# A change to a kernel

A Trainium2 kernel in Tile for eight cores. Each change is traced through the code before it is run; then its result is given, and at the end why.

## The inputs

From the reference program:

~~~python
kernel_name = 'mk_prb_d1_jaxref_r8_b8db9f'
~~~

The reference program's inputs, by name, type and shape, before any split over the cores:

~~~text
L0_attn_x: bfloat16 [4, 512, 256]
L0_attn_Wq: bfloat16 [256, 256]
L0_attn_Wk: bfloat16 [256, 16]
L0_attn_Wv: bfloat16 [256, 16]
L0_attn_Wo: bfloat16 [256, 256]
L0_attn_bo: bfloat16 [256]
L0_ffn_router_w: bfloat16 [256, 64]
L0_ffn_router_bias: bfloat16 [64]
L0_ffn_wg: bfloat16 [64, 256, 64]
L0_ffn_wu: bfloat16 [64, 256, 64]
L0_ffn_wd: bfloat16 [64, 64, 256]
L0_ffn_swg: bfloat16 [2, 256, 256]
L0_ffn_swu: bfloat16 [2, 256, 256]
L0_ffn_swd: bfloat16 [2, 256, 256]
~~~

## The kernel

This version passes the check below.

~~~python
from contextlib import ExitStack
import numpy as np
import ml_dtypes
import concourse.bass as bass
import concourse.tile as tile
from concourse import mybir
from concourse.libnrt import (
    PhysicalAddress,
    get_dma_mask_from_physical,
    logical_to_physical_core_id,
)
F32 = mybir.dt.float32
BF16 = mybir.dt.bfloat16
ALU = mybir.AluOpType
ACTF = mybir.ActivationFunctionType
AX = mybir.AxisListType
BF = ml_dtypes.bfloat16
def input_shard_spec():
    return {
        "L0_attn_x": (("core_a", "core_b"), None, None),
        "L0_attn_Wq": (None, "hbm"),
        "L0_attn_Wo": ("hbm", None),
        "L0_ffn_wg": ("hbm", None, None),
        "L0_ffn_wu": ("hbm", None, None),
        "L0_ffn_wd": ("hbm", None, None),
        "L0_ffn_swg": ("hbm", None, None),
        "L0_ffn_swu": ("hbm", None, None),
        "L0_ffn_swd": ("hbm", None, None),
    }
def _constants():
    ident = np.eye(128, dtype=np.float32)
    q = np.arange(128)[:, None] % 64
    sel = (np.arange(64)[None, :] > q).astype(np.float32)
    kk = np.arange(128)[:, None]
    j = np.arange(64)[None, :]
    mask_t = np.where((kk > j) & (kk <= j + 64), 3e38, 0.0)
    before = np.zeros((128, 64), np.float32)
    before[17::32] = -1e9
    packed = np.concatenate([ident, sel, mask_t, before], axis=1).astype(BF)
    inv = np.exp(-np.log(np.float32(10000.0)) * (np.arange(0, 8, 2, dtype=np.float32) / 8)).astype(np.float32)
    pos = np.arange(512, dtype=np.float32)
    th = (pos[:, None] * inv[None, :]).astype(np.float64)
    c, s = np.cos(th), np.sin(th)
    tab = np.concatenate([c, c, np.ones((512, 8)), -s, s], axis=1).astype(np.float32)
    tab = tab.reshape(4, 128, 24).transpose(1, 0, 2).copy()
    return packed, tab
def kernel(tc: tile.TileContext, ins: dict, outs: list) -> None:
    nc = tc.nc
    x, Wq, Wk, Wv, Wo, bo = (ins["L0_attn_" + n] for n in ("x", "Wq", "Wk", "Wv", "Wo", "bo"))
    rw, rb, wg, wu, wd, swg, swu, swd = (
        ins["L0_ffn_" + n]
        for n in ("router_w", "router_bias", "wg", "wu", "wd", "swg", "swu", "swd")
    )
    out = outs[0]
    packed_np, tab_np = _constants()
    packed_d = nc.inline_tensor(packed_np, name="packed_c")
    tab_d = nc.inline_tensor(tab_np, name="rope_c")
    with (
        ExitStack() as ctx,
        tc.sbuf_pool(name="main", bufs=1) as mp,
        tc.sbuf_pool(name="ffn", bufs=3) as fp,
        tc.psum_pool(name="psf", bufs=4) as psf,
        tc.psum_pool(name="psa", bufs=4) as psa,
    ):
        def T(shape, dt, name):
            return mp.tile(shape, dt, name=name)
        E = mybir.EngineType
        ctx.enter_context(tc.manual_schedule(engines={E.PE, E.Activation, E.DVE, E.Pool}))
        mine = bass.ds((nc.vector.partition_id() % 2) * 32, 32)
        zero = T([128, 128], BF16, "zero")
        nc.gpsimd.memset(zero[:], 0.0)
        xs = T([128, 4, 256], BF16, "xs")
        consts = T([128, 320], BF16, "consts")
        wqk = T([128, 2, 144], BF16, "wqk")
        def load_x(eng, h):
            eng.dma_start(
                xs[:, 2 * h : 2 * h + 2, :],
                x[0, h * 256 : h * 256 + 256].rearrange("(i p) d -> p i d", p=128),
            )
        load_x(nc.sync, 0)
        nc.scalar.dma_start(consts[:], packed_d[:])
        load_x(nc.sync, 1)
        nc.scalar.dma_start(wqk[:, :, 0:128], Wq.rearrange("(p k) c -> p k c", k=2))
        nc.gpsimd.dma_start(wqk[:, :, 128:144], Wk.rearrange("(p k) c -> p k c", k=2))
        tab = T([128, 4, 24], F32, "tab")
        nc.gpsimd.dma_start(tab[:], tab_d[:])
        ident = consts[:, 0:128]
        sel = consts[:, 128:192].bitcast(mybir.dt.uint16)
        maskt = consts[:, 192:256]
        before = consts[:, 256:320]
        wr = T([128, 2, 64], BF16, "wr")
        nc.sync.dma_start(wr[:], rw.rearrange("(p k) e -> p k e", k=2))
        wv = T([128, 2, 16], BF16, "wv")
        nc.sync.dma_start(wv[:], Wv.rearrange("(p k) c -> p k c", k=2))
        rbt = T([128, 64], BF16, "rbt")
        nc.sync.dma_start(rbt[:], rb[:].partition_broadcast(128))
        me = nc.sync.partition_id()
        swg_s = T([128, 2, 256], BF16, "swg_s")
        swu_s = T([128, 2, 256], BF16, "swu_s")
        swd_s = T([128, 2, 256], BF16, "swd_s")
        wu_s = [T([128, 2, 16, 64], BF16, f"wu_s{a}") for a in range(2)]
        wg_s = [T([128, 2, 16, 64], BF16, f"wg_s{a}") for a in range(2)]
        wd_s = [T([128, 8, 256], BF16, f"wd_s{a}") for a in range(2)]
        wo_s = T([128, 256], BF16, "wo_s")
        bo_b = T([128, 256], BF16, "bo_b")
        nc.sync.dma_start(swu_s[:], swu[0].rearrange("(p k) h -> p k h", k=2))
        def load_up(dst, src, a):
            for k in range(2):
                nc.sync.dma_start(
                    dst[a][:, k, :, :],
                    src[a * 16 : a * 16 + 16].rearrange("e (p k) f -> k p e f", k=2)[k],
                )
        load_up(wu_s, wu, 0)
        load_up(wu_s, wu, 1)
        nc.sync.dma_start(bo_b[:], bo[:].partition_broadcast(128))
        nc.sync.dma_start(swg_s[:], swg[0].rearrange("(p k) h -> p k h", k=2))
        load_up(wg_s, wg, 0)
        load_up(wg_s, wg, 1)
        nc.sync.dma_start(wo_s[:], Wo[:, :])
        nc.sync.dma_start(swd_s[:], swd[0].rearrange("(s p) d -> p s d", p=128))
        for a in range(2):
            nc.sync.dma_start(
                wd_s[a][:],
                wd[a * 16 : a * 16 + 16].rearrange("e (fi t) d -> (e fi) t d", fi=8),
            )
        xnT = T([128, 2, 576], BF16, "xnT")
        qpad = T([128, 4, 8, 32], BF16, "qpad")
        kpad = T([128, 4, 4, 32], BF16, "kpad")
        mpad = T([128, 8, 4, 32], BF16, "mpad")
        kT = T([128, 576], BF16, "kT")
        vsb = T([128, 8, 20], BF16, "vsb")
        ones = T([128, 128], BF16, "ones")
        mhalf = T([128, 2], F32, "mhalf")
        warm = T([128, 2], F32, "warm")
        ra = [T([128, 2, 9, 16], F32, f"ra{ip}") for ip in range(2)]
        rbm = [T([128, 2, 9, 16], F32, f"rbm{ip}") for ip in range(2)]
        nc.gpsimd.memset(mhalf[:], -0.5)
        nc.scalar.activation(warm[:], mhalf[:], ACTF.Exp)
        nc.gpsimd.memset(ones[:], 1.0)
        nc.gpsimd.memset(xnT[:, :, 0:64], 0.0)
        nc.gpsimd.memset(vsb[:, :, 16:17], 1.0)
        nc.gpsimd.memset(qpad[:].bitcast(F32), 0.0)
        nc.gpsimd.memset(qpad[:, :, :, 17:18], 1.0)
        for ip in range(2):
            nc.gpsimd.memset(rbm[ip][:, :, :, 8:16], 0.0)
        nc.gpsimd.tensor_copy(kT[:, 0:64], before)
        nc.vector.memset(mpad[:], 0.0)
        nc.vector.memset(kpad[:], 0.0)
        nc.vector.memset(kpad[:, :, :, 16:17], 4.0)
        hot = psf.tile([128, 4, 128], F32, name="hot", tag="f")
        for _ in range(5):
            nc.tensor.matmul(
                hot[:], zero[:], zero[:].unsqueeze(1).to_broadcast([128, 4, 128]), start=True, stop=True
            )
        st = T([128, 4, 6], F32, "st")
        mv = T([128, 4, 2], F32, "mv")
        rstd = T([128, 4], F32, "rstd")
        nmr = T([128, 4], F32, "nmr")
        vpe = T([128, 4], F32, "vpe")
        negm = T([128, 4], F32, "negm")
        xn = T([128, 4, 256], BF16, "xn")
        xT = T([128, 2, 512], BF16, "xT")
        pcm = psa.tile([128, 144], F32, name="pcm", tag="sc")
        plg = psa.tile([128, 448], F32, name="plg", tag="sc")
        pv = plg[:, 320:448].rearrange("p (b d) -> p b d", d=16)
        plg = plg[:, 0:320].rearrange("p (i e) -> p i e", e=64)
        wqc = T([128, 2, 144], BF16, "wqc")
        wq_h = wqc[:].rearrange("p k (h d) -> p k h d", d=16)
        tabr = T([128, 4, 24], F32, "tabr")
        cT = [T([128, 512], BF16, f"cT{a}") for a in range(2)]
        pqs_ = []
        def turn(src, dst, off, ip):
            pt = psf.tile([128, 2, 2, 128], BF16, name="ptx", tag="f")
            for ii in range(2):
                for k in range(2):
                    nc.tensor.transpose(
                        pt[:, k, ii, :],
                        src[:, ip * 2 + ii, :].rearrange("p (d k) -> p k d", k=2)[:, k, :],
                        ident,
                    )
            nc.scalar.copy(
                dst[:, :, off + ip * 256 : off + 256 + ip * 256], pt[:].rearrange("p k i t -> p k (i t)")
            )
        def proj(ip):
            pq = psa.tile([128, 2, 216], F32, name="pq", tag="sc")
            pqs_.append(pq)
            for ii in range(2):
                i = ip * 2 + ii
                for k in range(2):
                    xk = xT[:, k, i * 128 : 128 + i * 128]
                    nc.tensor.matmul(
                        pq[:, ii, 0:144], xk, wqc[:, k, :],
                        start=ii + k == 0, stop=k == 1, skip_group_check=True,
                    )
                    nc.tensor.matmul(
                        pq[:, ii, 144:216].rearrange("p (h s d) -> p h s d", s=2, d=4),
                        xk,
                        wq_h[:, k, :, 0:8].rearrange("p h (s d) -> p h s d", s=2)[:, :, ::-1, :],
                        start=False, stop=k == 1, skip_group_check=True,
                    )
        def stats(h):
            hs = slice(2 * h, 2 * h + 2)
            for i in (2 * h, 2 * h + 1):
                nc.vector.bn_stats(st[:, i, :], xs[:, i, :])
            for i in (2 * h, 2 * h + 1):
                nc.vector.bn_aggr(mv[:, i, :], st[:, i, :])
            nc.vector.tensor_scalar(vpe[:, hs], mv[:, hs, 1], 1e-5, None, ALU.add)
            nc.gpsimd.tensor_tensor(rstd[:, hs], vpe[:, hs], mhalf[:], ALU.pow)
            nc.vector.tensor_scalar(negm[:, hs], mv[:, hs, 0], -1.0, None, ALU.mult)
            return nc.gpsimd.tensor_tensor(nmr[:, hs], negm[:, hs], rstd[:, hs], ALU.mult)
        def norm(i):
            nc.vector.tensor_scalar(
                xn[:, i, :], xs[:, i, :], mv[:, i, 0:1], rstd[:, i : i + 1], ALU.subtract, ALU.mult
            )
        def rope_scale(ip):
            il = slice(ip * 2, ip * 2 + 2)
            nc.vector.tensor_tensor(
                tabr[:, il, :], tab[:, il, :], rstd[:, il].unsqueeze(2).to_broadcast([128, 2, 24]), ALU.mult
            )
        def rope(ip):
            il = slice(ip * 2, ip * 2 + 2)
            pqa = pqs_[ip][:, :, 0:144].rearrange("p i (h d) -> p i h d", d=16)
            pqs = pqs_[ip][:, :, 144:216].rearrange("p i (h d) -> p i h d", d=8)
            nc.vector.tensor_tensor(
                ra[ip][:], pqa, tabr[:, il, 0:16].unsqueeze(2).to_broadcast([128, 2, 9, 16]), ALU.mult
            )
            nc.vector.tensor_tensor(
                rbm[ip][:, :, :, 0:8], pqs, tabr[:, il, 16:24].unsqueeze(2).to_broadcast([128, 2, 9, 8]), ALU.mult
            )
        def rope_add(ip):
            il = slice(ip * 2, ip * 2 + 2)
            nc.gpsimd.tensor_tensor(
                kpad[:, il, :, 0:16],
                ra[ip][:, :, 8:9, :].to_broadcast([128, 2, 4, 16]),
                rbm[ip][:, :, 8:9, :].to_broadcast([128, 2, 4, 16]),
                ALU.add,
            )
            nc.vector.tensor_tensor(
                qpad[:, il, :, 0:16], ra[ip][:, :, 0:8, :], rbm[ip][:, :, 0:8, :], ALU.add
            )
        def lhs(ws, sh, t, k):
            if t < 2:
                return sh[:, k, t * 128 : (t + 1) * 128]
            a, tt = divmod(t - 2, 8)
            return ws[a][:, k, :, :].rearrange("p e (fi t) -> p (e fi) t", fi=8)[:, :, tt]
        uT = [T([128, 512], BF16, f"uT{t}") for t in range(18)]
        hT = [T([128, 512], BF16, f"hT{t}") for t in range(18)]
        def up(t, cols=(0, 512), ks=(0, 1), pu=None, pool=None):
            if pu is None:
                pu = (pool or psf).tile([128, 512], F32, name="pu", tag="sc" if pool else "f")
            for k in ks:
                nc.tensor.matmul(
                    pu[:, cols[0] : cols[1]],
                    lhs(wu_s, swu_s, t, k), xnT[:, k, 64 + cols[0] : 64 + cols[1]],
                    start=k == 0, stop=k == 1,
                )
            return pu
        late = (7, 9, 11, 13, 15)
        def evac(t, pu):
            if t in late:
                nc.vector.tensor_tensor(uT[t][:], pu[:], cT[(t - 2) // 8][:], ALU.mult)
                return
            nc.scalar.copy(uT[t][:], pu[:])
        def weigh(t):
            nc.gpsimd.tensor_tensor(uT[t][:], uT[t][:], cT[(t - 2) // 8][:], ALU.mult)
        turn(xs, xT, 0, 0)
        stats(0)
        turn(xs, xT, 0, 1)
        for k in range(2):
            nc.tensor.matmul(pcm[:], ones[:], wqk[:, k, :], start=k == 0, stop=k == 1)
        for k in range(2):
            nc.tensor.matmul(plg[:, 4, :], ones[:], wr[:, k, :], start=k == 0, stop=k == 1)
        for i in range(4):
            for k in range(2):
                nc.tensor.matmul(
                    plg[:, i, :], xT[:, k, i * 128 : (i + 1) * 128], wr[:, k, :], start=k == 0, stop=k == 1
                )
        stats(1)
        norm(0)
        nc.scalar.activation(xn[:, 1, :], xs[:, 1, :], ACTF.Identity, bias=nmr[:, 1:2], scale=rstd[:, 1:2])
        lgs = T([128, 5, 64], F32, "lgs")
        nc.scalar.copy(lgs[:], plg)
        turn(xn, xnT, 64, 0)
        nc.vector.scalar_tensor_tensor(
            wqc[:], pcm[:].unsqueeze(1).to_broadcast([128, 2, 144]), -1.0 / 256.0, wqk[:], ALU.mult, ALU.add
        )
        rope_scale(0)
        norm(2)
        norm(3)
        rope_scale(1)
        proj(0)
        turn(xn, xnT, 64, 1)
        proj(1)
        S4 = [128, 4, 64]
        lg = T(S4, F32, "lg")
        lb = T(S4, F32, "lb")
        m8 = T([128, 4, 8], F32, "m8")
        nlmax = T([128, 4], F32, "nlmax")
        ex = T(S4, F32, "ex")
        den = T([128, 4], F32, "den")
        cdup = T([128, 4, 2, 16, 8], BF16, "cdup")
        nc.gpsimd.tensor_tensor(
            lb[:], lgs[:, 4:5, :].to_broadcast(S4), nmr[:].unsqueeze(2).to_broadcast(S4), ALU.mult
        )
        rope(0)
        rope_add(0)
        nc.gpsimd.tensor_tensor(lg[:], lgs[:, 0:4, :], rstd[:].unsqueeze(2).to_broadcast(S4), ALU.mult)
        rope(1)
        pus = [up(t, (0, 256)) for t in range(2)]
        qT1 = [T([128, 4, 128], BF16, f"qT1{h}") for h in range(2)]
        qT2 = [T([128, 4, 128], BF16, f"qT2{h}") for h in range(2)]
        def qh(i, j):
            return qpad[:, i, 4 * j : 4 * j + 4, :].rearrange("p h d -> p (h d)")
        def turn_q(hf):
            pool, tag = ((psa, "sc"), (psf, "f"))[hf]
            pt = pool.tile([128, 6, 128], BF16, name="ptq", tag=tag)
            for ii in range(2):
                nc.tensor.transpose(
                    pt[:, 4 + ii, :], kpad[:, hf * 2 + ii, :, :].rearrange("p r d -> p (r d)"), ident
                )
            for ii in range(2):
                for j in range(2):
                    nc.tensor.transpose(
                        pt[:, 2 * ii : 2 * ii + 2, j * 64 : j * 64 + 64], qh(hf * 2 + ii, j), ident
                    )
            dst = kT[:, 64 + hf * 256 : 320 + hf * 256]
            src = pt[:, 4:6, :].rearrange("p i t -> p (i t)")
            if hf == 0:
                nc.vector.tensor_scalar(dst, src, 0.25, None, ALU.mult)
                nc.vector.tensor_copy(qT1[hf][:], pt[:, 0:4, :])
            else:
                nc.scalar.mul(dst, src, 0.25)
                nc.scalar.copy(qT1[hf][:], pt[:, 0:4, :])
        def router_max():
            nc.vector.tensor_reduce(nlmax[:], lg[:], axis=AX.X, op=ALU.max, negate=True)
        def router_exp():
            nc.scalar.activation(ex[:], lg[:], ACTF.Exp)
        def router_top():
            for i in range(4):
                nc.vector.max(m8[:, i, :], lb[:, i, :])
            for i in range(4):
                nc.vector.scalar_tensor_tensor(
                    ex[:, i, :], lb[:, i, :], m8[:, i, 3:4], ex[:, i, :], ALU.is_ge, ALU.mult,
                    accum_out=den[:, i : i + 1],
                )
            nc.vector.reciprocal(den[:], den[:])
        def router_dup(tiles):
            for i in tiles:
                nc.vector.tensor_scalar(
                    cdup[:, i, :, :, :].rearrange("p a e f -> p (a e) f"),
                    ex[:, i, mine].unsqueeze(2).to_broadcast([128, 32, 8]),
                    den[:, i : i + 1], None, ALU.mult,
                )
        ptc_ = [None, None]
        def router_transpose(a):
            pt = ptc_[a] = psa.tile([128, 512], BF16, name="ptc", tag="sc")
            for i in range(4):
                nc.tensor.transpose(
                    pt[:, i * 128 : (i + 1) * 128],
                    cdup[:, i, a, :, :].rearrange("p e f -> p (e f)"),
                    ident,
                )
        def router_copy(a):
            nc.vector.tensor_copy(cT[a][:], ptc_[a][:])
        PT = [T([128, 4, 4, 128], BF16, f"PT{hf}") for hf in range(2)]
        asb = T([128, 8, 4, 16], BF16, "asb")
        aT = T([128, 512], BF16, "aT")
        ps_ = {}
        pst_ = {}
        def score(hf, gp):
            ps = ps_[hf, gp] = [psa.tile([128, 4, 128], F32, name="ps", tag="sc") for _ in range(2)]
            for bi in range(4):
                b = hf * 4 + bi
                for g in (gp, gp + 1):
                    nc.tensor.matmul(
                        ps[g - gp][:, bi, :],
                        qT1[hf][32 * g : 32 * g + 32, bi, :],
                        kT[32 * g : 32 * g + 32, b * 64 : b * 64 + 128],
                        start=True, stop=True,
                    )
        def merge(hf, gp):
            ps = ps_[hf, gp]
            for g in (gp, gp + 1):
                nc.vector.copy_predicated(
                    ps[g - gp][:, :, 64:128],
                    sel.unsqueeze(1).to_broadcast([128, 4, 64]),
                    ps[g - gp][:, :, 0:64],
                )
        def reduce(hf, gp):
            ps = ps_[hf, gp]
            for g in (gp, gp + 1):
                nc.vector.tensor_reduce(
                    mpad[:, hf * 4 : hf * 4 + 4, g, 16], ps[g - gp][:, :, 64:128],
                    axis=AX.X, op=ALU.max, negate=True,
                )
        ptm_ = [None, None]
        def fold_max(hf):
            pool, tag = ((psf, "f"), (psa, "sc"))[hf]
            pt = ptm_[hf] = pool.tile([128, 4, 128], BF16, name="ptm", tag=tag)
            for bi in range(4):
                nc.tensor.transpose(
                    pt[:, bi, :], mpad[:, hf * 4 + bi, :, :].rearrange("p g d -> p (g d)"), ident
                )
        def fold_add(hf):
            nc.vector.tensor_tensor(qT2[hf][:], ptm_[hf][:], qT1[hf][:], ALU.add)
        def probs_mm(hf, gp):
            ps = pst_[hf, gp] = [psa.tile([128, 4, 128], F32, name="pst", tag="sc") for _ in range(2)]
            for bi in range(4):
                b = hf * 4 + bi
                for g in (gp, gp + 1):
                    nc.tensor.matmul(
                        ps[g - gp][:, bi, :],
                        kT[32 * g : 32 * g + 32, b * 64 : b * 64 + 128],
                        qT2[hf][32 * g : 32 * g + 32, bi, :],
                        start=True, stop=True,
                    )
        def probs_exp(hf, gp):
            ps = pst_[hf, gp]
            for g in (gp, gp + 1):
                nc.scalar.activation(PT[hf][:, g, :, :], ps[g - gp][:], ACTF.Exp)
        def window(hf, gp):
            pr = PT[hf][:, gp : gp + 2, :, :].rearrange("p g b (j q) -> p (g b j) q", j=2)
            nc.vector.tensor_tensor(
                pr, pr, maskt.unsqueeze(1).to_broadcast([128, 16, 64]), ALU.min
            )
        po_ = [None, None]
        def attend(hf):
            po = po_[hf] = psa.tile([128, 4, 4, 17], F32, name="po", tag="sc")
            for bi in range(4):
                b = hf * 4 + bi
                for g in range(4):
                    nc.tensor.matmul(
                        po[:, bi, g, :], PT[hf][:, g, bi, :], vsb[:, b, 0:17], start=True, stop=True
                    )
        def attend_norm(hf):
            po = po_[hf]
            rec = T([128, 4, 4], F32, f"rec{hf}")
            nc.vector.reciprocal(rec[:], po[:, :, :, 16])
            nc.vector.tensor_tensor(
                asb[:, hf * 4 : hf * 4 + 4, :, :],
                po[:, :, :, 0:16],
                rec[:].unsqueeze(3).to_broadcast([128, 4, 4, 16]),
                ALU.mult,
            )
        pa_ = [None, None]
        def attend_turn(hf):
            pa = pa_[hf] = psa.tile([128, 4, 64], F32, name="pa", tag="sc")
            for bi in range(4):
                for j in range(2):
                    nc.tensor.matmul(
                        pa[64 * j : 64 * j + 64, bi, :],
                        asb[:, hf * 4 + bi, :, :].rearrange("p g d -> p (g d)"),
                        ident[:, 64 * j : 64 * j + 64],
                        start=True, stop=True,
                    )
        def attend_copy(hf):
            nc.scalar.copy(aT[:, hf * 256 : hf * 256 + 256], pa_[hf][:].rearrange("p b q -> p (b q)"))
        xh = T([128, 4, 256], F32, "xh")
        recv = [T([128, 8, 256], BF16, f"recv{i}") for i in range(4)]
        pgs = {}
        def gate(t, ks=(0, 1)):
            if 0 in ks:
                pool, tag = (psa, "sc") if t in (4, 5) else (psf, "f")
                pgs[t] = pool.tile([128, 512], F32, name="pg", tag=tag)
            for k in ks:
                nc.tensor.matmul(
                    pgs[t][:], lhs(wg_s, swg_s, t, k), xnT[:, k, 64:576], start=k == 0, stop=k == 1
                )
        def ups(*ts):
            for t in ts:
                evac(t, up(t))
        def values(bs):
            for b in bs:
                for k in range(2):
                    nc.tensor.matmul(
                        pv[:, b, :], xnT[:, k, b * 64 : b * 64 + 128], wv[:, k, :], start=k == 0, stop=k == 1
                    )
        values(range(4))
        turn_q(0)
        rope_add(1)
        nc.gpsimd.tensor_tensor(lg[:], lg[:], lb[:], ALU.add)
        nc.gpsimd.tensor_tensor(lb[:], lg[:], rbt[:].unsqueeze(1).to_broadcast(S4), ALU.add)
        for t in range(2):
            up(t, (256, 512), pu=pus[t])
        values(range(4, 8))
        nc.scalar.copy(vsb[:, :, 0:16], pv)
        evac(0, pus[0])
        evac(1, pus[1])
        def half(t):
            return up(t, ks=(0,))
        def rest(t, pu):
            evac(t, up(t, ks=(1,), pu=pu))
        pu2 = up(2)
        score(0, 0)
        score(0, 2)
        router_max()
        merge(0, 0)
        reduce(0, 0)
        turn_q(1)
        evac(2, pu2)
        nc.gpsimd.tensor_tensor(lg[:], lg[:], nlmax[:].unsqueeze(2).to_broadcast(S4), ALU.add)
        for i in range(2):
            nc.gpsimd.memset(recv[i][:, :, :].bitcast(F32), 0.0)
        merge(0, 2)
        reduce(0, 2)
        ups(3, 4)
        score(1, 0)
        merge(1, 0)
        ups(5)
        router_exp()
        ups(6)
        fold_max(0)
        fold_add(0)
        reduce(1, 0)
        router_top()
        ups(8)
        pu10 = half(10)
        probs_mm(0, 0)
        probs_exp(0, 0)
        rest(10, pu10)
        pu12 = up(12)
        probs_mm(0, 2)
        score(1, 2)
        merge(1, 2)
        reduce(1, 2)
        probs_exp(0, 2)
        evac(12, pu12)
        ups(14, 16, 17)
        for i in range(2, 4):
            nc.gpsimd.memset(recv[i][:, :, :].bitcast(F32), 0.0)
        for i in range(4):
            nc.gpsimd.tensor_tensor(xh[:, i, :], xs[:, i, :], bo_b[:], ALU.add)
        gate(0)
        fold_max(1)
        router_dup((0, 1))
        fold_add(1)
        router_dup((2, 3))
        gate(1)
        probs_mm(1, 0)
        probs_mm(1, 2)
        probs_exp(1, 0)
        probs_exp(1, 2)
        window(0, 0)
        window(0, 2)
        gate(2)
        gate(3, ks=(0,))
        router_transpose(0)
        gate(3, ks=(1,))
        router_transpose(1)
        router_copy(0)
        router_copy(1)
        for t in (2, 3, 4, 5, 6, 8, 10, 12, 14, 16, 17):
            weigh(t)
        attend(0)
        attend_norm(0)
        window(1, 0)
        window(1, 2)
        gate(4)
        gate(5)
        attend_turn(0)
        outv = out.rearrange("c (i p) d -> i p c d", p=128)
        recv = [recv0[:] for recv0 in recv]
        pieces = [(0, 0, 256), (1, 0, 256), (2, 0, 256), (3, 0, 128), (3, 128, 256)]
        with tc.collective(
            replica_groups=[list(range(8))],
            shared_outs=recv,
            sems=5,
        ) as cc:
            pos = {}
            def down(n, t):
                i, lo, hi = pieces[n]
                if t == 0:
                    pos[n] = psa.tile([128, 256], F32, name=f"pout{n}", tag="sc")
                w = swd_s[:, t, lo:hi] if t < 2 else wd_s[(t - 2) // 8][:, (t - 2) % 8, lo:hi]
                nc.tensor.matmul(
                    pos[n][:, lo:hi], hT[t][:, i * 128 : i * 128 + 128], w, start=t == 0, stop=False
                )
            def project(n):
                i, lo, hi = pieces[n]
                nc.tensor.matmul(
                    pos[n][:, lo:hi], aT[:, i * 128 : i * 128 + 128], wo_s[:, lo:hi], start=False, stop=True
                )
                nc.vector.scalar_tensor_tensor(
                    recv[i][:, 0, lo:hi], xh[:, i, lo:hi], 0.5, pos[n][:, lo:hi], ALU.mult, ALU.add
                )
            def exchange(first, ns):
                for arm in tc.SwitchCoreId([mybir.EngineType.Pool], n=128):
                    rank = arm.logical % 8
                    if rank == 0:
                        if first:
                            cc.wait_entry_barrier(synchronizes=[recv[3][:, 1:8, :]])
                        inc = 0
                        for r in range(1, 8):
                            src = logical_to_physical_core_id(arm.logical + r, arm.node_id_4)
                            inc += bin(get_dma_mask_from_physical(src, arm.pa.phys)).count("1")
                        for n in ns:
                            i, lo, hi = pieces[n]
                            cc.wait_inc(cc.sems[n], inc, acquire=[recv[i][:, 1:8, lo:hi]])
                    else:
                        dst = logical_to_physical_core_id(arm.logical - rank, arm.node_id_4)
                        pa = PhysicalAddress.from_phys(dst, node_id=arm.node_id_4)
                        for n in ns:
                            i, lo, hi = pieces[n]
                            cc.remote_dma(
                                recv[i][:, rank, lo:hi],
                                recv[i][:, 0, lo:hi],
                                remote_sem=cc.sems[n],
                                pid=pa.pnc,
                                routing_id=pa.rid,
                                dma_engine_mask=get_dma_mask_from_physical(arm.pa.phys, dst),
                            )
            fins = [T([128, 4, 256], BF16, f"fin{i}") for i in range(4)]
            def finish(n):
                i, lo, hi = pieces[n]
                r2 = recv[i].rearrange("p (c s) d -> p c s d", s=2)
                nc.vector.tensor_tensor(
                    fins[i][:, :, lo:hi], r2[:, :, 0, lo:hi], r2[:, :, 1, lo:hi], ALU.add
                )
                if hi == 256:
                    with tc.If(me == 0):
                        nc.sync.dma_start(outv[i], fins[i][:])
            def hidden(t):
                sg = fp.tile([128, 512], BF16, name="sg", tag="sg")
                nc.scalar.activation(sg[:], pgs[t][:], ACTF.Silu)
                nc.vector.tensor_tensor(hT[t][:], sg[:], uT[t][:], ALU.mult)
            extra = {7: 11, 9: 13, 11: 15}
            pu7 = up(7, pool=psa)
            hidden(0)
            attend_copy(0)
            gate(6)
            hidden(1)
            down(0, 0)
            hidden(2)
            pu9 = up(9)
            hidden(3)
            evac(7, pu7)
            down(0, 1)
            gate(7)
            hidden(4)
            attend(1)
            attend_norm(1)
            down(0, 2)
            gate(8)
            hidden(5)
            evac(9, pu9)
            for t in range(6, 18):
                if t > 8:
                    gate(t)
                if t == 8:
                    attend_turn(1)
                    attend_copy(1)
                hidden(t)
                if t in extra:
                    evac(extra[t], up(extra[t]))
                down(0, t - 3)
            for t in range(13):
                down(1, t)
            for t in range(15, 18):
                down(0, t)
            for t in range(13, 18):
                down(1, t)
            for n in range(5):
                if n > 1:
                    for t in range(18):
                        down(n, t)
                project(n)
                if n == 1:
                    exchange(True, (0, 1))
                if n == 2:
                    finish(0)
                if n == 3:
                    finish(1)
            exchange(False, (2, 3, 4))
            for n in (2, 3, 4):
                finish(n)
~~~

## The check

Each version is built for the chip and then run in the instruction-level simulator with its race detector on. The run must end, and the outputs must be finite and agree with the reference within bounds. A version can fail by a data race, a semaphore race, a deadlock, NaN or inf, wrong values, a read of memory that it has not written, or a refusal by the build. The simulator fills memory that was never written with NaN and refuses most reads of bytes that still belong to an earlier tile. Tile gives a tile its slot at its first write; tiles of one tag take their slots in the order in which the code first writes them, while other ready work may be reordered; a deadlock over slots is found when the kernel is built.

## Change 1, to the kernel above

~~~diff
--- before.py
+++ after.py
@@ -4,6 +4,7 @@
 import concourse.bass as bass
 import concourse.tile as tile
 from concourse import mybir
+from concourse.masks import make_identity
 from concourse.libnrt import (
     PhysicalAddress,
     get_dma_mask_from_physical,
@@ -28,7 +29,6 @@
         "L0_ffn_swd": ("hbm", None, None),
     }
 def _constants():
-    ident = np.eye(128, dtype=np.float32)
     q = np.arange(128)[:, None] % 64
     sel = (np.arange(64)[None, :] > q).astype(np.float32)
     kk = np.arange(128)[:, None]
@@ -36,7 +36,7 @@
     mask_t = np.where((kk > j) & (kk <= j + 64), 3e38, 0.0)
     before = np.zeros((128, 64), np.float32)
     before[17::32] = -1e9
-    packed = np.concatenate([ident, sel, mask_t, before], axis=1).astype(BF)
+    packed = np.concatenate([sel, mask_t, before], axis=1).astype(BF)
     inv = np.exp(-np.log(np.float32(10000.0)) * (np.arange(0, 8, 2, dtype=np.float32) / 8)).astype(np.float32)
     pos = np.arange(512, dtype=np.float32)
     th = (pos[:, None] * inv[None, :]).astype(np.float64)
@@ -70,7 +70,7 @@
         zero = T([128, 128], BF16, "zero")
         nc.gpsimd.memset(zero[:], 0.0)
         xs = T([128, 4, 256], BF16, "xs")
-        consts = T([128, 320], BF16, "consts")
+        consts = T([128, 192], BF16, "consts")
         wqk = T([128, 2, 144], BF16, "wqk")
         def load_x(eng, h):
             eng.dma_start(
@@ -78,22 +78,25 @@
                 x[0, h * 256 : h * 256 + 256].rearrange("(i p) d -> p i d", p=128),
             )
         load_x(nc.sync, 0)
-        nc.scalar.dma_start(consts[:], packed_d[:])
         load_x(nc.sync, 1)
         nc.scalar.dma_start(wqk[:, :, 0:128], Wq.rearrange("(p k) c -> p k c", k=2))
         nc.gpsimd.dma_start(wqk[:, :, 128:144], Wk.rearrange("(p k) c -> p k c", k=2))
-        tab = T([128, 4, 24], F32, "tab")
-        nc.gpsimd.dma_start(tab[:], tab_d[:])
-        ident = consts[:, 0:128]
-        sel = consts[:, 128:192].bitcast(mybir.dt.uint16)
-        maskt = consts[:, 192:256]
-        before = consts[:, 256:320]
+        ident_t = T([128, 128], BF16, "ident")
+        nc.gpsimd.memset(ident_t[:], 0.0)
+        make_identity(nc, ident_t[:], nomemset=True)
+        ident = ident_t[:]
+        sel = consts[:, 0:64].bitcast(mybir.dt.uint16)
+        maskt = consts[:, 64:128]
+        before = consts[:, 128:192]
         wr = T([128, 2, 64], BF16, "wr")
         nc.sync.dma_start(wr[:], rw.rearrange("(p k) e -> p k e", k=2))
+        tab = T([128, 4, 24], F32, "tab")
+        nc.sync.dma_start(tab[:], tab_d[:])
         wv = T([128, 2, 16], BF16, "wv")
         nc.sync.dma_start(wv[:], Wv.rearrange("(p k) c -> p k c", k=2))
         rbt = T([128, 64], BF16, "rbt")
-        nc.sync.dma_start(rbt[:], rb[:].partition_broadcast(128))
+        nc.gpsimd.dma_start(rbt[:], rb[:].partition_broadcast(128))
+        nc.gpsimd.dma_start(consts[:], packed_d[:])
         me = nc.sync.partition_id()
         swg_s = T([128, 2, 256], BF16, "swg_s")
         swu_s = T([128, 2, 256], BF16, "swu_s")
@@ -135,7 +138,7 @@
         ra = [T([128, 2, 9, 16], F32, f"ra{ip}") for ip in range(2)]
         rbm = [T([128, 2, 9, 16], F32, f"rbm{ip}") for ip in range(2)]
         nc.gpsimd.memset(mhalf[:], -0.5)
-        nc.scalar.activation(warm[:], mhalf[:], ACTF.Exp)
+        nc.scalar.activation(warm[:], zero[:, 0:2], ACTF.Exp)
         nc.gpsimd.memset(ones[:], 1.0)
         nc.gpsimd.memset(xnT[:, :, 0:64], 0.0)
         nc.gpsimd.memset(vsb[:, :, 16:17], 1.0)
@@ -143,7 +146,6 @@
         nc.gpsimd.memset(qpad[:, :, :, 17:18], 1.0)
         for ip in range(2):
             nc.gpsimd.memset(rbm[ip][:, :, :, 8:16], 0.0)
-        nc.gpsimd.tensor_copy(kT[:, 0:64], before)
         nc.vector.memset(mpad[:], 0.0)
         nc.vector.memset(kpad[:], 0.0)
         nc.vector.memset(kpad[:, :, :, 16:17], 4.0)
@@ -156,7 +158,6 @@
         mv = T([128, 4, 2], F32, "mv")
         rstd = T([128, 4], F32, "rstd")
         nmr = T([128, 4], F32, "nmr")
-        vpe = T([128, 4], F32, "vpe")
         negm = T([128, 4], F32, "negm")
         xn = T([128, 4, 256], BF16, "xn")
         xT = T([128, 2, 512], BF16, "xT")
@@ -198,16 +199,16 @@
                         wq_h[:, k, :, 0:8].rearrange("p h (s d) -> p h s d", s=2)[:, :, ::-1, :],
                         start=False, stop=k == 1, skip_group_check=True,
                     )
-        def stats(h):
-            hs = slice(2 * h, 2 * h + 2)
+        def bn(h):
             for i in (2 * h, 2 * h + 1):
                 nc.vector.bn_stats(st[:, i, :], xs[:, i, :])
             for i in (2 * h, 2 * h + 1):
                 nc.vector.bn_aggr(mv[:, i, :], st[:, i, :])
-            nc.vector.tensor_scalar(vpe[:, hs], mv[:, hs, 1], 1e-5, None, ALU.add)
-            nc.gpsimd.tensor_tensor(rstd[:, hs], vpe[:, hs], mhalf[:], ALU.pow)
+        def scales(h):
+            hs = slice(2 * h, 2 * h + 2)
+            nc.gpsimd.scalar_tensor_tensor(rstd[:, hs], mv[:, hs, 1], 1e-5, mhalf[:], ALU.add, ALU.pow)
             nc.vector.tensor_scalar(negm[:, hs], mv[:, hs, 0], -1.0, None, ALU.mult)
-            return nc.gpsimd.tensor_tensor(nmr[:, hs], negm[:, hs], rstd[:, hs], ALU.mult)
+            nc.gpsimd.tensor_tensor(nmr[:, hs], negm[:, hs], rstd[:, hs], ALU.mult)
         def norm(i):
             nc.vector.tensor_scalar(
                 xn[:, i, :], xs[:, i, :], mv[:, i, 0:1], rstd[:, i : i + 1], ALU.subtract, ALU.mult
@@ -264,7 +265,8 @@
         def weigh(t):
             nc.gpsimd.tensor_tensor(uT[t][:], uT[t][:], cT[(t - 2) // 8][:], ALU.mult)
         turn(xs, xT, 0, 0)
-        stats(0)
+        bn(0)
+        scales(0)
         turn(xs, xT, 0, 1)
         for k in range(2):
             nc.tensor.matmul(pcm[:], ones[:], wqk[:, k, :], start=k == 0, stop=k == 1)
@@ -275,8 +277,9 @@
                 nc.tensor.matmul(
                     plg[:, i, :], xT[:, k, i * 128 : (i + 1) * 128], wr[:, k, :], start=k == 0, stop=k == 1
                 )
-        stats(1)
+        bn(1)
         norm(0)
+        scales(1)
         nc.scalar.activation(xn[:, 1, :], xs[:, 1, :], ACTF.Identity, bias=nmr[:, 1:2], scale=rstd[:, 1:2])
         lgs = T([128, 5, 64], F32, "lgs")
         nc.scalar.copy(lgs[:], plg)
@@ -303,6 +306,7 @@
             lb[:], lgs[:, 4:5, :].to_broadcast(S4), nmr[:].unsqueeze(2).to_broadcast(S4), ALU.mult
         )
         rope(0)
+        nc.gpsimd.tensor_copy(kT[:, 0:64], before)
         rope_add(0)
         nc.gpsimd.tensor_tensor(lg[:], lgs[:, 0:4, :], rstd[:].unsqueeze(2).to_broadcast(S4), ALU.mult)
         rope(1)
~~~

### Trace

1. The hunks, in order.
- Import: adds `make_identity`.
- `_constants`: drops `ident`; `packed` becomes sel 64 + mask_t 64 + before 64 = 192 columns.
- `consts` shrinks from 320 to 192 columns.
- Loads: the `consts` load moves from the scalar queue to the gpsimd queue, after `rbt`, which moves from sync to gpsimd. `tab` moves from gpsimd to sync. The new tile `ident_t` gets a Pool memset and `make_identity(..., nomemset=True)`. The slices `sel`, `maskt`, `before` shift down by 128.
- `warm` reads `zero[:, 0:2]` instead of `mhalf[:]`.
- The `kT[:, 0:64]` copy moves from the early Pool memsets to between `rope(0)` and `rope_add(0)`.
- `vpe` goes. `stats` splits into `bn` and `scales`, with one Pool `scalar_tensor_tensor` for `rstd`.
- Calls: `bn(0); scales(0)` in the old place; `bn(1); norm(0); scales(1)` replaces `stats(1); norm(0)`.
No PSUM tag, collective semaphore or loop bound is touched.

2. Column indices of `consts`. The concatenation is `[sel, mask_t, before]`, so sel is 0–63, mask 64–127, before 128–191. The new slices are `consts[:, 0:64]`, `64:128` and `128:192`. They match. The uint16 bitcast of 64 bf16 elements gives 64 elements, and bf16 1.0 has nonzero bits. Source and tile are both [128, 192] BF16, so the DMA does not cast. Closed.

3. Identity. Is every byte of `ident_t` written before PE reads it? `nc.gpsimd.memset(ident_t[:], 0.0)` writes all 128 by 128 elements; `make_identity(nc, ident_t[:], nomemset=True)` then sets the diagonal. Its body is not printed. Its name and flag say that it fills the ones on a cleared tile, which is the state supplied. If it runs on Pool, which is manually scheduled, it follows the memset in program order. The Trainium skill (GPSIMD Engine Reference) warns that consecutive Pool instructions do not hold the cores together when one core reads what another wrote; a memset and a per-element select over the same partitions keep each core on its own 16 partitions. Tile tracks the write and the PE read of the tile, so the first `turn(xs, xT, 0, 0)` waits.
The dtype is BF16, as before, so a transpose into the BF16 `pt` keeps its types. `attend_turn` slices `ident[:, 64 * j : 64 * j + 64]`, which is inside 128 columns. The diagonal of ones is exact in bf16. No further use of an identity from `consts` remains. Closed as far as the printed lines go.

4. Name use: `T([128, 128], BF16, "ident")` in pool `main`; no other tile has this name. `consts` loses 256 bytes a partition and `ident` adds 256, while `vpe` goes; SBUF does not grow.

5. DMA moves. `tab` on sync is F32 from an F32 inline tensor, so HWDGE need not cast. `rbt` on gpsimd broadcasts `rb` over 128 partitions; the DMA skill page allows a source to repeat. A cast would also be legal there. `wr` and `wv` stay on sync. Readers: `rope_scale(0)` reads `tab`; the Pool add for `lb` reads `rbt`; both come later in the program and are tracked. The Pool-queue DMAs are now Wk, `rbt` and `consts`, all loads into fresh tiles with nothing to wait for. Can Pool block on itself? None of the three reads something that Pool writes later, so no cycle forms.

6. `warm`. `zero` is memset as the first Pool instruction, in full, so columns 0–1 are written. The ACTIVATE takes BF16 in and F32 out, shape [128, 2] both. exp(0) = 1, finite, and nothing reads `warm`. The move also frees `mhalf` from this reader; its memset remains ahead of `scales(0)`. Closed.

7. The moved `kT[:, 0:64]` copy. Who reads these bytes first? `score` reads `kT[32*g : 32*g+32, b*64 : b*64+128]`; for hf=0, b=0 that is columns 0–127. `score(0, 0)` is written after `turn_q(0)`, and the copy sits before `rope_add(0)`, earlier still. `turn_q(0)` writes columns 64–319 and `turn_q(1)` 320–575, disjoint from 0–63. `probs_mm(0, ...)` comes later too. `before` sits at row 17 of each 32-row group, paired with the 1.0 in `qpad[..., 17:18]`, unchanged. The copy waits on the `consts` DMA, which was issued earlier on the same Pool queue; it does not depend on `rope_add(0)`. Closed by the copy's position ahead of `score(0, 0)`.

8. Is `consts` late for another reader? `sel` is read in `merge(0, 0)`, `maskt` in `window(0, 0)`; both are far below, and Tile waits for the load.

9. The new Pool instruction: `nc.gpsimd.scalar_tensor_tensor(rstd[:, hs], mv[:, hs, 1], 1e-5, mhalf[:], ALU.add, ALU.pow)`. Shapes: h=0 gives hs=0:2, in0 [128, 2] with stride 2, in1 [128, 2], out [128, 2]; h=1 gives 2:4. Order of operations: the uses in the passing code, such as `wqc` = (pcm * -1/256) + wqk, show (in0 op0 scalar) op1 in1. So the result is (var + 1e-5) ** -0.5, the former value. All operands are SBUF F32, so the ban on Pool touching PSUM does not apply. Is the instruction legal on Pool? Pool already runs `tensor_tensor` with `ALU.pow`; for the fused form on Pool the Trainium skill does not say. No printed line refuses it, and no line proves it. This stays a residual risk of a build refusal.

10. Cross-engine order with the split. DVE order: bn(0), negm 0:2, bn(1), norm(0), negm 2:4, then `wqc`, `rope_scale(0)`, norm(2), norm(3). Pool order: rstd 0:2, nmr 0:2, rstd 2:4, nmr 2:4.
- rstd 0:2 needs bn(0).
- nmr 0:2 needs negm 0:2, which DVE issues without waiting on Pool.
- norm(0) needs rstd 0:2; Pool needs nothing from behind norm(0) to produce it.
- rstd 2:4 needs bn(1), ahead of norm(0). nmr 2:4 needs negm 2:4, after norm(0), which is satisfied by then.
No cycle. ACT's `xn[:, 1]` needs nmr[:, 1:2] and rstd[:, 1:2], from `scales(0)`. norm(2) and norm(3) read rstd 2:4, and `lb` on Pool reads all of `nmr` after `scales(1)`. Every column of rstd, nmr and negm has a writer ahead of its first reader.

11. The removed parts. `vpe` had one reader, the old `pow`, replaced in the same hunk. The old `stats` returned an instruction that no caller used. PE order stands: `turn`, `pcm`, `plg`, second `turn`. The slots of tags "f" and "sc" are written in the same sequence as before, so slot waits keep their order. The PE waits for `ident`, whose Pool producers wait on no PE work.

12. Weighing. Values are the same, each moved read has its writer ahead of it, and the DVE–Pool exchange is acyclic. The riskiest new access is the fused Pool `pow` with its strided `mv[:, hs, 1]`; it is closed for value and shape by the formula in step 9, and only its acceptance on Pool stays unproved. Next comes `make_identity`, whose body is unseen but whose memset is supplied. The forecast is a pass, with a build refusal as the main alternative.

Verdict before the run: it passes the check (chance of passing: 80 in 100).

### Result

The version was refused by the build.

~~~text
ValueError: I-251: Engine Pool is invalid for TensorScalarPtr instruction. Must be DVE. A scalar_tensor_tensor runs only on the Vector engine (DVE), and the compiler refuses the program. Use nc.vector.scalar_tensor_tensor
~~~

## Trying a fix

Step 9 left this open: the message refuses Pool the fused `rstd` instruction, `nc.gpsimd.scalar_tensor_tensor`, which must be on DVE. The repair restores `vpe`: DVE adds 1e-5, Pool keeps its accepted `tensor_tensor` with `ALU.pow`. A fused DVE `pow` appears nowhere in the passing code.

~~~diff
--- before.py
+++ after.py
@@ -159,4 +159,5 @@
         rstd = T([128, 4], F32, "rstd")
         nmr = T([128, 4], F32, "nmr")
+        vpe = T([128, 4], F32, "vpe")
         negm = T([128, 4], F32, "negm")
         xn = T([128, 4, 256], BF16, "xn")
@@ -207,5 +208,6 @@
         def scales(h):
             hs = slice(2 * h, 2 * h + 2)
-            nc.gpsimd.scalar_tensor_tensor(rstd[:, hs], mv[:, hs, 1], 1e-5, mhalf[:], ALU.add, ALU.pow)
+            nc.vector.tensor_scalar(vpe[:, hs], mv[:, hs, 1], 1e-5, None, ALU.add)
+            nc.gpsimd.tensor_tensor(rstd[:, hs], vpe[:, hs], mhalf[:], ALU.pow)
             nc.vector.tensor_scalar(negm[:, hs], mv[:, hs, 0], -1.0, None, ALU.mult)
             nc.gpsimd.tensor_tensor(nmr[:, hs], negm[:, hs], rstd[:, hs], ALU.mult)
~~~

Both restored instructions passed before in the same forms, and no other Pool `scalar_tensor_tensor` is printed. `vpe` costs 16 bytes a partition before padding. For h=1 the DVE add follows `norm(0)`, which needs only `rstd` columns 0 and 1, written by `scales(0)`, so no cycle forms. The remaining risk is a second fault hidden by the refusal, most likely in `make_identity` or the moved loads. A pass is likely. Chance of passing: 90 in 100.

The patched version passed the check.

The pass confirms that `scales` builds and runs with the add on DVE and `ALU.pow` on Pool, though not on a chip. The patch cures the fault. It gives up the fusion, and Pool's second `rstd` now waits behind `norm(0)`; the add could instead end `bn(h)`, untested. The forecast says `norm(0)` "needs only `rstd` columns 0 and 1"; it reads `rstd` column 0, besides `xs` and `mv`.

## Why change 1 failed

The rule comes from the build: it ties a `scalar_tensor_tensor` to the Vector engine, whatever its ALU operations, shapes or order. Before the change the add was a DVE `tensor_scalar` and only the power, as a `tensor_tensor`, was on Pool, so each form was on an engine that takes it. `scales(0)` and `scales(1)` both emit the fused call.

On a chip. The build refuses this version, so no program exists and nothing reaches a chip.

The trace in hindsight. Step 9 reached the right line and asked the right question, "Is the instruction legal on Pool?", then left it as "a residual risk of a build refusal" and let the pass stand. It leaned on Pool already running `tensor_tensor` with `ALU.pow`, which shows that the power operation is accepted there and nothing about the fused form. The printed code gave a hint: the other `scalar_tensor_tensor` calls, for `wqc`, in `router_top` and in `project`, are all `nc.vector`, while the Pool compute calls of the passing kernel are `memset`, `tensor_copy` and `tensor_tensor`. The calls for `wqc` and in `project` also read PSUM, so only the one in `router_top` shows the form on SBUF data; the hint is suggestive, not proof.

Step 12 ranked the right access as the riskiest, but its closing for value and shape does not bear on engine legality. Step 11 misstates the order on PE if its "second `turn`" is `turn(xs, xT, 0, 1)`: that call is written ahead of the `pcm` and `plg` matmuls. Its conclusion that the order stands holds, because the change does not move any of these. Step 10 found no cycle between DVE and Pool. In the patched version the second `vpe` add adds one more DVE-to-Pool link behind `norm(0)`, which waits only for work of `scales(0)` on Pool, and the run ended without a deadlock.

To carry over. When a change fuses two operations into one instruction on another engine, check that this instruction form is allowed on that engine; a `scalar_tensor_tensor` is refused on Pool even when its ALU operation `pow` already runs there in a `tensor_tensor`.
